# A change to a kernel

A Trainium2 kernel in raw Bass. Each change is traced through the code before it is run; then its result is given, and at the end why.

## The inputs

From the reference program:

~~~python
kernel_name = 'mk_gnn_resnorm_d2_gnn_r8_77a32c'
~~~

The reference program's inputs, by name, type and shape:

~~~text
x: float32 [6250, 128]
src: int32 [200000]
dst: int32 [200000]
edge_attr_128: float32 [200000, 128]
L0_gnn_msg_W1: float32 [384, 128]
L0_gnn_msg_b1: float32 [128]
L0_gnn_msg_W2: float32 [128, 128]
L0_gnn_msg_b2: float32 [128]
L0_gnn_upd_W1: float32 [256, 128]
L0_gnn_upd_b1: float32 [128]
L0_gnn_upd_W2: float32 [128, 128]
L0_gnn_upd_b2: float32 [128]
L0_gnn_ln_gamma: float32 [128]
L0_gnn_ln_beta: float32 [128]
L1_gnn_W1: float32 [256, 128]
L1_gnn_b1: float32 [128]
L1_gnn_W2: float32 [128, 128]
L1_gnn_b2: float32 [128]
~~~

## The kernel

This version passes the check below. Parts that the changes do not touch are left out, as marked.

~~~python
import numpy as np
import concourse.bass as bass
from concourse import mybir
from contextlib import ExitStack
F32, BF16, F16, I32 = mybir.dt.float32, mybir.dt.bfloat16, mybir.dt.float16, mybir.dt.int32
ALU = mybir.AluOpType
ACT = mybir.ActivationFunctionType
AX = mybir.AxisListType
N_NODES, N_EDGES, D = 6250, 200000, 128
P = 128
QT, GQ = 4, 7
GT = QT * GQ
GE = GT * P
GROUPS = -(-N_EDGES // GE)
TILES = GROUPS * GT
QUADS = GROUPS * GQ
EP = TILES * P
NB = -(-N_NODES // P)
NP_ = NB * P
NW = NP_ + P
# ... lines 21 to 33 left out
CQ, RE = 2, 3
CE = CQ * QT * P
UB, LAST_B, FINE = 4, 46, 28
SLACK = 40
# ... lines 38 to 43 stand in the diff
CLEARED = 96
CH = 7
CHUNKS = NB // CH
PARTS = [(0, 13), (13, 25), (25, 37), (37, NB)]
CN = CH * P
HN = CN // 2
# ... lines 50 to 61 left out
def plan_visits(units):
    done, visits, s = [0] * GROUPS, [], 0
    while sum(done) < GROUPS * NB:
        ready = max([hi for lo, hi, s0 in units if s0 + U_LEN <= s], default=0)
        zeroed = max([hi for lo, hi, s0 in units if s0 + 1 <= s], default=0)
# ... lines 67 to 105 left out
    slot, before, offset, pieces, landed, used, late = {}, {}, {}, {}, {}, {}, 0
# ... lines 107 to 127 left out
    at, last = {}, 0
    for s in sorted(VISITS_AT):
        last = max(last, s - (AHEAD if s >= QUADS + AHEAD + LEAD else LEAD), -1 if BEFORE[s] is None else BEFORE[s])
# ... lines 131 to 134 left out
    bank, freed, last = [], [], [None, None]
# ... lines 136 to 156 left out
def bass_gnn_two_layers(nc, x_nm, xT, eT, src_pt, dst_pt, src_row, dst_row, dst_first, dst_last,
                        mW1, mb1, mW2, mb2, uW1, ub1, uW2, ub2, gamma, beta, W1, b1, W2, b2, out,
                        force_general=False):
    def dram(name, shape, dt):
        return nc.dram_tensor(name, shape, dt).ap()
    P_d = dram("P_d", (NP_, D), F32)
# ... lines 163 to 170 left out
    with ExitStack() as top:
        def sem(name, ctx=top):
            return ctx.enter_context(nc.semaphore(name))
        def sb(name, shape, dt=F32, ctx=top):
            return ctx.enter_context(nc.sbuf_tensor(name, shape, dt))
        sumT = sb("sumT", [P, NW])
        deg = sb("deg", [P, NW])
        flag = sb("flag", [1, 1], I32)
        offs = sb("offs", [1, QUADS], I32)
        gbase = sb("gbase", [1, GROUPS], I32)
        ident = sb("ident", [P, P])
# ... lines 182 to 188 left out
        iotaK = [sb(f"iotaK{j}", [P, KR, A2 * w // KR + 2], F16) for j, (w0, w) in enumerate(WIN)]
        wc = sb("wc", [P, D])
        eps_col = sb("eps_col", [P, 1])
        biases = [sb(f"bias{k}", [BK, D], BF16) for k in range(3)]
        rdeg_in = sem("rdeg_in")
        w1, w2, b1_sb, b2bc = sb("l1_w1", [P, 2, D]), sb("l1_w2", [P, D]), sb("l1_b1", [P, 1]), sb("l1_b2", [P, D])
        l1_in = sem("l1_in")
# ... lines 196 to 209 stand in the diff
            names = locals()
            edges = run_parts(nc, (build_prepare, build_edges), ("", ""), lambda n: sem(n, both), names)
        unused = edges["fast_only"]
        with ExitStack() as ctx:
            build_nodes(nc, ctx, lambda n: unused.pop() if unused else sem(n, ctx), lambda n, s, d=F32: sb(n, s, d, ctx), locals())
def run_parts(nc, builders, prefixes, sem, v):
    parts = []
    for build, prefix in zip(builders, prefixes):
        with ExitStack() as ctx:
            parts.append(build(nc, ctx, sem, lambda n, s, d=F32: ctx.enter_context(nc.sbuf_tensor(prefix + n, s, d)), v))
# ... lines 220 to 242 left out
def build_prepare(nc, ctx, sem, sb, v):
    P_d, Q_d, rel_d = v["P_d"], v["Q_d"], v["rel_d"]
    pid_i, pid, ident, identb, iota = v["pid_i"], v["pid"], v["ident"], v["identb"], v["iota"]
    flag, offs, gbase, pidq = v["flag"], v["offs"], v["gbase"], v["pidq"]
    zrow, onesb = v["zrow"], v["onesb"]
# ... lines 248 to 278 stand in the diff
    st_q = [sem(f"st_q{i}") for i in range(QR)]
    zeroed = sem("zeroed")
    def sync(sp):
        sp.dma_start(wab[:], v["mW1"][0:2 * D, :].rearrange("(c k) n -> k c n", c=2)).then_inc(w_in, 16)
# ... lines 283 to 294 stand in the diff
            sp.dma_start(v["ub1_sb"][:], v["ub1"].rearrange("(n a) -> n a", a=1)).then_inc(u_in, 16)
        for to, a in ((v["ub2bc"], v["ub2"]), (v["gbc"], v["gamma"]), (v["bbc"], v["beta"])):
            sp.dma_start(to[:], a.partition_broadcast(P)).then_inc(u_in, 16)
        sp.wait_ge(made, 6)
        sp.dma_start(Q_d[NP_:NW, :], zeros[:]).then_inc(st_z, 16)
        for c in range(CHUNKS):
# ... lines 301 to 309 stand in the diff
                sp.wait_ge(rel_ready, 1)
                for k in range(2):
                    sp.dma_start(rel_d.rearrange("(g k c) -> k g c", k=2, c=RC)[k], relR[k * GROUPS:(k + 1) * GROUPS, :]).then_inc(st_r, 16)
            if c == 5:
                sp.wait_ge(st_r, 32)
                for i in range(RE):
                    sp.dma_start(v["rel_c"][i][:], rel_d[i * CE:(i + 1) * CE].partition_broadcast(KQ)).then_inc(v["r_in"][i], 16)
    def gpsimd(pool):
        pool.iota(pid_i[:], [[0, 1]], base=0, channel_multiplier=1).then_inc(made, 1)
        pool.iota(iota[:], [[1, P]], base=0, channel_multiplier=0, allow_small_or_imprecise_dtypes=True).then_inc(made, 1)
        pool.memset(ident[:], 0.0).then_inc(made, 1)
        pool.memset(identb[:], 0.0).then_inc(made, 1)
        pool.memset(zeros[:], 0.0).then_inc(made, 1)
# ... lines 323 to 326 left out
        pool.iota(first_i[:], [[0, 1]], base=0, channel_multiplier=GE * N_NODES // N_EDGES).then_inc(made, 1)
# ... lines 328 to 333 left out
        for t, (w0, w) in zip(iotaK, WIN):
            n = A2 * w // KR
            pool.iota(t[:, :, 0:n], [[n, KR], [1, n]], base=w0, **wide).then_inc(made, 1)
        pool.wait_ge(made, 10)
        for m in (ident, identb):
            pool.affine_select(out=m[:], in_=m[:], compare_op=ALU.not_equal, fill=1.0, base=0,
                               pattern=[[-1, P]], channel_multiplier=1).then_inc(made, 1)
        pool.wait_ge(s_in, 16)
        for c in range(GT):
# ... lines 343 to 385 stand in the diff
                act.dma_start(RB_i[k * GROUPS:(k + 1) * GROUPS, :],
                              firsts[0:TILES].rearrange("(g t) -> g t", t=GT)[:, 0:1]).then_inc(r_in, 16)
        act.dma_start(F_i[:], bass.AP(firsts.tensor, firsts.offset, [[GT, GROUPS], [1, GT + 1]])).then_inc(t_in, 16)
# ... lines 389 to 398 stand in the diff
        def first_part(c):
            act.wait_ge(qf_out, c + 1)
            if c >= QR:
                act.wait_ge(st_q[c % QR], 16 * (c // QR))
            nc.scalar.activation(Qst[c % QR][:, :, 0, :], qf[c % 2][:], ACT.Copy).then_inc(q1_out, 1)
# ... lines 404 to 428 stand in the diff
            n[0] += 1
            ins.then_inc(dv, 1)
            dve.wait_ge(dv, n[0])
        V = nc.vector
# ... lines 433 to 443 stand in the diff
            Fq = q3(F)[:, :, 0:1].broadcast_to([GROUPS, GQ, QT])
            V.tensor_tensor(q3(dF[:]), q3(F), Fq, ALU.subtract)
            link(V.tensor_tensor(q3(dL[:]), q3(L_i[:]), Fq, ALU.subtract))
            for j, (w0, w) in enumerate(WIN):
                V.tensor_scalar(q3(bad[:, 0, :])[:, :, j], q3(dF[:])[:, :, j], float(w0), None, ALU.is_lt)
                V.tensor_scalar(q3(bad[:, 1, :])[:, :, j], q3(dL[:])[:, :, j], float(w0 + w - 1), None, ALU.is_gt)
            last = V.tensor_tensor(bad[:, 2, :], F_i[:, 1:GT + 1], F, ALU.is_le)
            link(last)
            off = q3(F)[:, :, 0]
            V.tensor_tensor(dF[:, 0:GQ], off, F_i[:, 0:1].broadcast_to([GROUPS, GQ]), ALU.subtract)
            dve.wait_ge(made, 6)
            V.tensor_tensor(dF[:, GQ:GQ + 1], F_i[:, 0:1], first_i[0:GROUPS, :], ALU.subtract)
            V.tensor_tensor(dL[:, 1:GQ], off[:, 1:GQ], off[:, 0:GQ - 1], ALU.subtract)
            link(V.tensor_tensor(dL[:, GQ:GQ + 1], L_i[:, GT - 1:GT], F_i[:, 0:1], ALU.subtract))
            V.tensor_scalar(bad[:, 3, 1:GQ], dL[:, 1:GQ], float(W0 - 1), None, ALU.is_gt)
            V.tensor_tensor(dL[:, 2 * GQ:3 * GQ], q3(L_i[:])[:, :, QT - 1], F_i[:, 0:1].broadcast_to([GROUPS, GQ]),
                            ALU.subtract).then_inc(dv, 1)
            n[0] += 1
            dve.wait_ge(dv, n[0])
            for q in range(GQ):
                V.tensor_scalar(bad[:, 5, q:q + 1], dF[:, q:q + 1], float(NLO[q]), None, ALU.is_lt)
                V.tensor_scalar(bad[:, 5, GQ + q:GQ + q + 1], dL[:, 2 * GQ + q:2 * GQ + q + 1], float(NLO[q] + WN - 1), None,
                                ALU.is_gt)
            V.tensor_scalar(bad[:, 4, 0:1], dL[:, GQ:GQ + 1], float(GW - 1), None, ALU.is_gt)
            V.tensor_scalar(bad[:, 4, 3:4], dF[:, GQ:GQ + 1], float(SLACK), None, ALU.is_gt)
# ... lines 469 to 475 stand in the diff
            link(V.tensor_scalar(offs[:], orow[:], 0.0, float(LASTQ), ALU.max, ALU.min))
            V.tensor_scalar(gbase[:], F1[:, :, 0], 0.0, float(NP_ - 1), ALU.max, ALU.min)
        dve.wait_ge(made, 1)
        link(V.tensor_scalar(pid_i[:], pid_i[:], 171.0, None, ALU.mult))
        link(V.tensor_scalar(pid_i[:], pid_i[:], 9, None, ALU.arith_shift_right))
# ... lines 481 to 497 stand in the diff
                dve.wait_ge(q1_out, c + 1)
                if c >= 2:
                    dve.wait_ge(q3_out, c - 1)
                V.tensor_tensor(qr[c % 2][:], qf[c % 2][:], Qst[c % QR][:, :, 0, :], ALU.subtract).then_inc(r_out, 1)
            if i >= 2:
# ... lines 503 to 518 stand in the diff
        for i in range(PR):
            eng.wait_ge(st_p[i], 16 * len(range(i, CHUNKS, PR)))
    def banks_read(eng):
        eng.wait_ge(weights_ready, 1)
# ... lines 523 to 529 stand in the diff
    iotaL, iotaN, iotaK = v["iotaL"], v["iotaN"], v["iotaK"]
    sumT, deg, eps_col, biases, u_in = v["sumT"], v["deg"], v["eps_col"], v["biases"], v["u_in"]
    gath, src_i, g_in = v["gath"], v["src_i"], v["g_in"]
    eT_c, rel_c, wab = v["eT_c"], v["rel_c"], v["wab"]
    u1a, wagg, bagg, u2, ub1, ub2bc, gbc, bbc = (v[n] for n in ("u1a", "wagg", "bagg", "u2", "ub1_sb", "ub2bc", "gbc", "bbc"))
    ps_pre = [ctx.enter_context(nc.psum_tensor(f"ps_pre{k}", [P, QT * D], F32)) for k in range(2)]
    ps_cnt = ctx.enter_context(nc.psum_tensor("ps_cnt", [P, 2, 512], F32))
    ps_sum = ctx.enter_context(nc.psum_tensor("ps_sum", [P, 512], F32))
    ps_l1 = [ctx.enter_context(nc.psum_tensor(f"ps_l1{k}", [P, 512], F32)) for k in range(2)]
# ... lines 539 to 546 left out
    with ExitStack() as shared:
        gen = general_path(nc, shared, lambda n: next(either), lambda n, s, d=F32: shared.enter_context(nc.sbuf_tensor(n, s, d)),
# ... lines 549 to 565 left out
    first_i = [v["first_i0"], sb("first_i1", [P, GT], I32)]
# ... lines 567 to 570 left out
    blk_i, low_i = sb("blk_i", [P, GT], I32), sb("low_i", [P, GT], I32)
# ... lines 572 to 578 left out
    pre = [sb(f"pre{k}", [P, QT * D]) for k in range(2)]
# ... lines 580 to 585 left out
    xT_l = [gath[:, i, :] for i in range(GQ)] + [xT_u]
    x_l = [t[:, UB * D:2 * UB * D] for t in eT_c] + [t[:].rearrange("p t n -> p (t n)") for t in h] + [
        hT_u, z_u[:].rearrange("p j n -> p (j n)"), xT1_u]
    hT_l, z_l = pre, [t[:, 0:UB * D] for t in eT_c]
    ps_h, ps_y = ps_pre, [ps_cnt[:, k, :] for k in range(2)]
# ... lines 591 to 597 stand in the diff
    turn_mm, turned = v["turn_mm"], v["turned"]
    nodes = sem("nodes")
# ... lines 600 to 602 left out
    pre_add, silu, cnt_copy = sem("pre_add"), sem("silu"), sem("cnt_copy")
    carried = sem("carried")
    changed = sem("sums_changed")
    dv = sem("key_parts")
# ... lines 607 to 623 left out
        lo, hi = LAST_UNITS[w]
        return slice(lo * P, hi * P), hi - lo
# ... lines 626 to 631 stand in the diff
            sp.dma_start(Qw[g % 2][:, 0, :], bass.AP(first.tensor, first.offset, [[D, KQ], [1, D]])).then_inc(q_in[g % 2], 16)
            sp.dma_start(Qw[g % 2][:, 1:GQ, :], bass.AP(rest.tensor, rest.offset, [[D, KQ], [3 * D * (NLO[2] - NLO[1]), GQ - 1],
# ... lines 634 to 640 stand in the diff
        def load_visits(s):
            r = SLOT[s]
            if BEFORE[s] is not None:
                sp.wait_ge(l1_mm, VISITS_AT[BEFORE[s]][-1] + 1)
            if r >= RA:
                sp.wait_ge(cnt_mm, NQ)
            if r >= RA + 2:
                sp.wait_ge(c_out[(r - RA - 2) // 3], 16 * len(PARTS) * (GROUPS // 2))
# ... lines 649 to 692 left out
        def fast():
            load_q(0)
            load_ids(1)
            v["table_stored"](sp)
            for s in range(ENDQ):
                g, q = divmod(s, GQ)
                if q == 1 and 1 <= g < GROUPS - 1:
                    sp.wait_ge(sum_mm, g * GQ)
                    load_ids(g + 1)
                unit_loads(s)
                unit_degrees(s)
# ... lines 704 to 709 stand in the diff
            sp.wait_ge(dg_io, 64 * len(UNITS))
            for r in range(RZ):
                sp.wait_ge(l_out[r], 16 * len(range(r, len(LAST_UNITS), RZ)))
        def general(sp):
            for i in range(RE):
                sp.wait_ge(r_in[i], 16)
# ... lines 716 to 723 stand in the diff
        def load_last(w):
            cols, n = last_columns(w)
            r = w % RL
            if w == 0:
                pool.wait_ge(pre_add, NQ)
                pool.wait_ge(sum_mm, NQ)
            u = next(u for u, (b0, b1, s0) in enumerate(UNITS) if LAST_UNITS[w][1] <= b1)
# ... lines 731 to 736 left out
                pool.wait_ge(l_z, w - RL + 1)
            pool.dma_start(xT_l[r][:, 0:n * P], v["x1T_d"][:, cols]).then_inc(l_xT_in[r], 16)
# ... lines 739 to 755 stand in the diff
                cols, n = last_columns(w)
                pool.wait_ge(changed, CHANGE["visit", LAST_VISIT[w]])
                pool.wait_ge(dg_io, 64 * (1 + next(u for u, (b0, b1, s0) in enumerate(UNITS) if LAST_UNITS[w][1] <= b1)))
# ... lines 759 to 772 stand in the diff
            Fq = first_i[k][:].rearrange("p (q t) -> p q t", t=QT)[:, :, 0:1].broadcast_to([P, GQ, QT])
# ... lines 774 to 781 stand in the diff
            for j, (w0, w) in enumerate(WIN):
# ... lines 783 to 788 stand in the diff
        def expand(s):
            c, o = s // CQ, (s % CQ) * QT * P
            if s % CQ == 0:
                dve.wait_ge(r_in[c % RE], 16 * (c // RE + 1))
            if s >= 2:
                dve.wait_ge(pre_mm, s - 1)
            V.tensor_scalar(nodeE[s % 2][:], rel_c[c % RE][:, o:o + QT * P], pidq[0:KQ, s % GQ:s % GQ + 1], None, ALU.is_equal).then_inc(nodes, 1)
# ... lines 796 to 805 left out
        def add(s):
            g, q = divmod(s, GQ)
            dve.wait_ge(pre_mm, s + 1)
            if s >= 2:
                dve.wait_ge(silu, s - 1)
# ... lines 811 to 818 stand in the diff
            if g >= 1:
                dve.wait_ge(changed, CHANGE["sums", g] - 1)
            V.tensor_tensor(sumT[:, bass.ds(base, P)], ps_sum[:, 0:P], sumT[:, bass.ds(base, P)], ALU.add)
            V.tensor_tensor(deg[0:1, bass.ds(base, P)], ps_sum[0:1, P:2 * P], deg[0:1, bass.ds(base, P)],
                            ALU.add).then_inc(changed, 1)
# ... lines 824 to 835 left out
        def add_visits(s):
# ... lines 837 to 839 left out
            for i, base in zip(ids, bases):
                dve.wait_ge(changed, CHANGE["visit", i] - 1)
                V.tensor_tensor(sumT[:, bass.ds(base, GW)], l1_part(i), sumT[:, bass.ds(base, GW)],
                                ALU.add).then_inc(changed, 1)
# ... lines 844 to 862 left out
        def link(ins):
            parts[0] += 1
            ins.then_inc(u_dv, 1)
            dve.wait_ge(u_dv, parts[0])
# ... lines 867 to 955 left out
        def fast():
# ... lines 957 to 962 left out
            for s in range(ENDQ):
# ... lines 964 to 978 left out
                if g + 1 < GROUPS and q == 2:
                    make_keys(g + 1)
                if g + 1 < GROUPS and q == 5:
# ... lines 982 to 988 stand in the diff
        T = nc.tensor
        def turn(s):
            pe.wait_ge(g_in[s], 16 * QT)
            if s >= 2:
                pe.wait_ge(turned, s - 1)
            for t in range(QT):
                last = T.matmul(ps_l1[s % 2][:, t * P:(t + 1) * P], gath[:, s, t * D:(t + 1) * D], ident[:], is_transpose=True,
                                start=True, stop=True)
            last.then_inc(turn_mm, 1)
        def products(s):
            g, q = divmod(s, GQ)
# ... lines 1000 to 1008 stand in the diff
                pe.wait_ge(pre_add, s - 1)
            for t in range(QT):
                e0 = ((s % CQ) * QT + t) * P
                o = ps_pre[x][:, t * D:(t + 1) * D]
# ... lines 1013 to 1018 stand in the diff
            g, q = divmod(s, GQ)
            x = s % 2
# ... lines 1021 to 1023 left out
            for b in range(2):
                o = ps_cnt[:, b, 0:AB * W0].rearrange("p (a d) -> p a d", d=W0)
                for j, (w0, w) in enumerate(WIN):
# ... lines 1027 to 1104 left out
        def last_step(w, k):
            if k == 0:
# ... lines 1107 to 1118 left out
                T.matmul(o, w1[:, 1, :], sumT[:, cols], start=False, stop=True).then_inc(l_hidden, 1)
# ... lines 1120 to 1131 left out
        def fast():
            products(0)
            count(0)
            for s in range(ENDQ):
# ... lines 1136 to 1142 left out
                for w, k in LAST_AT.get(s, ()):
                    last_step(w, k)
                if s < NQ:
# ... lines 1146 to 1152 stand in the diff
        def copy_counts(s, off, off_next):
            g, q = divmod(s, GQ)
            k, x = g % 2, s % 2
# ... lines 1156 to 1158 left out
            A.activation(counts[k][:].rearrange("p (b a) d -> p b a d", b=2)[:, :, :, bass.ds(off, W0)],
                         ps_cnt[:, :, 0:AB * W0].rearrange("p b (a d) -> p b a d", d=W0),
                         ACT.Copy).then_inc(cnt_copy, 1)
            if q < GQ - 1 and s + 1 < NQ:
                act.wait_ge(cnt_copy, s + 1)
                A.activation(carry[1 - x][:].unsqueeze(2), counts[k][:, :, bass.ds(off_next, 1)],
                             ACT.Copy).then_inc(carried, 1)
        def turn(s):
            act.wait_ge(turn_mm, s + 1)
            A.activation(gath[:, s, :], ps_l1[s % 2][:], ACT.Copy).then_inc(turned, 1)
        def load_chunk_of(s):
            c = s // CQ + RE
            if s % CQ == CQ - 1 and c < QUADS // CQ and s < NQ:
                act.wait_ge(nodes, s + 1)
                act.dma_start(rel_c[c % RE][:], v["rel_d"][c * CE:(c + 1) * CE].partition_broadcast(KQ)).then_inc(r_in[c % RE], 16)
                act.wait_ge(pre_mm, s + 1)
                act.dma_start(eT_c[c % RE][:], v["eT"][:, c * CE:(c + 1) * CE]).then_inc(e_in[c % RE], 16)
        def store(g, part):
            lo, hi = PARTS[part]
            act.wait_ge(cnt_copy, min(g * GQ + GQ, NQ))
# ... lines 1179 to 1265 left out
        def fast():
# ... lines 1267 to 1269 left out
            for s in range(ENDQ):
                if s < NQ:
# ... lines 1272 to 1274 left out
                    if s % GQ < GQ - 1 and s + 1 < NQ:
# ... lines 1276 to 1280 left out
                if 1 <= s % GQ <= len(PARTS) and 1 <= s // GQ <= GROUPS:
                    store(s // GQ - 1, s % GQ - 1)
# ... lines 1283 to 1294 stand in the diff
        return
# ... lines 1296 to 1301 stand in the diff
    L = f"{layer}"
    src_c, dst_c = sb("g_src" + L, [P, 1], I32), sb("g_dst" + L, [P, 1], I32)
    dst_r = sb("g_dst_r" + L, [P, P], I32)
    same = sb("g_same" + L, [P, P])
    before = sb("g_before" + L, [P, P])
    tmp = sb("g_tmp" + L, [P, P])
    dup = sb("g_dup" + L, [P, 1])
    row_to = sb("g_row_to" + L, [P, 1], I32)
# ... lines 1310 to 1320 left out
    turn, done = sem("g_turn" + L), sem("g_done" + L)
    DVE_STEPS = 7
    def sync(sp):
# ... lines 1324 to 1328 left out
        sp.wait_ge(zr, 16 * (NW // P + layer))
        with sp.Fori(0, TILES) as t:
            sp.wait_ge(done, t + 1)
# ... lines 1332 to 1341 left out
    def gpsimd(pool):
# ... lines 1343 to 1348 left out
        table = v["P_d"] if layer == 0 else v["x1_d"]
# ... lines 1350 to 1369 left out
        V = nc.vector
# ... lines 1371 to 1373 left out
            def link(ins):
                k[0] += 1
                ins.then_inc(vm, 1)
                dve.wait_ge(vm, DVE_STEPS * t + k[0])
# ... lines 1378 to 1411 left out
    def tensor(pe):
        T = nc.tensor
        with pe.Fori(0, TILES) as t:
            if layer == 0:
                pe.wait_ge(ld["e"], 16 * (t + 1))
                T.matmul(ps_a[:, 0:D], e_buf[:, 0:P], wc[:], start=True, stop=True).then_inc(pm, 1)
# ... lines 1418 to 1422 left out
        with pe.Fori(0, NB) as b:
            pe.wait_ge(bk, 16 * (b + 1))
            T.matmul(ps_a[:, 0:P], back[:, 0:D], ident[:], is_transpose=True, start=True, stop=True)
            T.matmul(ps_a[0:1, P:2 * P], back[:, D:SW], ident[:], start=True, stop=True).then_inc(pm, 1)
            pe.wait_ge(bc, b + 2)
    return dict(sync=sync, gpsimd=gpsimd, vector=vector, scalar=scalar, tensor=tensor, bc=bc)
def build_nodes(nc, ctx, sem, sb, v):
# ... lines 1430 to 1433 left out
    for build, prefix in ((update_0, "u0_"), (sums_1, ""), (update_1, "")):
        with ExitStack() as part:
            parts.append(build(nc, part, sem, lambda n, s, d=F32: part.enter_context(nc.sbuf_tensor(prefix + n, s, d)), v))
            v = {**v, **parts[-1]}
    def program(name, eng):
# ... lines 1439 to 1445 stand in the diff
            program("sync", sp)
        @block.tensor
# ... lines 1448 to 1470 left out
        last = V.bn_stats(st[:, j % CH, :], z[:, j, :])
    link(last)
    for j in range(c * CH, (c + 1) * CH):
        last = V.bn_aggr(mv[:, j, :], st[:, j % CH, :])
# ... lines 1475 to 1480 left out
def update_0(nc, ctx, sem, sb, v):
    sumT, deg, ident = v["sumT"], v["deg"], v["ident"]
    x1, x1T = v["x1"], v["x1T"]
    u1a, wagg, bagg, u2, ub1, ub2bc, gbc, bbc = (v[n] for n in ("u1a", "wagg", "bagg", "u2", "ub1_sb", "ub2bc", "gbc", "bbc"))
# ... lines 1485 to 1504 left out
    stat1, x_norm, t_mm, t_cp, dv, dg_ready = (sem(f"u0_{n}") for n in ("stat1", "x_norm", "t_mm", "t_cp", "dv", "dg_ready"))
# ... lines 1506 to 1524 left out
    def transpose(pe, c):
# ... lines 1526 to 1529 left out
        for j in range(CH):
            last = T.matmul(ps_t[:, j // 4, (j % 4) * D:(j % 4 + 1) * D], x1[:, c * CH + j, :], ident[:],
                            is_transpose=True, start=True, stop=True)
# ... lines 1533 to 1605 left out
        V = nc.vector
        n = [0]
        def link(ins):
            n[0] += 1
            ins.then_inc(dv, 1)
            dve.wait_ge(dv, n[0])
# ... lines 1612 to 1645 left out
def sums_1(nc, ctx, sem, sb, v):
    ps = [ctx.enter_context(nc.psum_tensor(f"ps_n{i}", [P, 512], F32)) for i in range(2)]
    gen = general_path(nc, ctx, sem, sb, v, 1, None, ps[0], ps[1])
    def settled(eng):
        for done in (v["x_norm"], v["t_cp"]):
# ... lines 1651 to 1673 left out
def update_1(nc, ctx, sem, sb, v):
    sumT, rdeg = v["sumT"], v["deg"]
# ... lines 1676 to 1683 left out
    dv, scaled, h_mm, h_act, y_mm, z_add, var_ok, sd_ok, stat, normed, stored = (
        sem(f"u1_{n}") for n in ("dv", "scaled", "h_mm", "h_act", "y_mm", "z_add", "var_ok", "sd_ok", "stat", "normed",
                                 "stored"))
# ... lines 1687 to 1744 left out
        V = nc.vector
        n = [0]
        def link(ins):
            n[0] += 1
            ins.then_inc(dv, 1)
            dve.wait_ge(dv, n[0])
# ... lines 1751 to 1768 left out
def kernel(x, src, dst, edge_attr_128, L0_gnn_msg_W1, L0_gnn_msg_b1, L0_gnn_msg_W2, L0_gnn_msg_b2, L0_gnn_upd_W1,
# ... lines 1770 to 1777 left out
    eT = np.zeros((D, EP), e.dtype)
# ... lines 1779 to 1800 left out
~~~

## The check

Each version is built for the chip and then run in the instruction-level simulator with its race detector on. The run must end, and the outputs must be finite and agree with the reference within bounds. A version can fail by a data race, a semaphore race, a deadlock, NaN or inf, wrong values, a read of memory that it has not written, or a refusal by the build. The simulator fills memory that was never written with NaN and refuses most reads of bytes that still belong to an earlier tile.

## Change 1, to the kernel above

~~~diff
--- before.py
+++ after.py
@@ -38,6 +38,7 @@
 U_LEN = 9
 VB, RA, RT, LEAD, AHEAD = 14, 4, 12, 4, 10
 RL, RZ = 8, 3
+GS, RS = 9, 3
 NQ = -(-(-(-N_EDGES // P)) // QT)
 FULL = -(-N_EDGES // P)
 LASTQ = P - W0
@@ -196,14 +197,15 @@
         u1a, wagg, bagg, u2 = sb("u1a", [P, D]), sb("wagg", [P, D]), sb("bagg", [1, D]), sb("u2", [P, D])
         ub1_sb, ub2bc, gbc, bbc = sb("ub1_sb", [P, 1]), sb("ub2bc", [P, D]), sb("gbc", [P, D]), sb("bbc", [P, D])
         with ExitStack() as both:
-            gath = sb("gath", [P, GQ, QT * D], F32, both)
-            src_i = [sb(f"src_i{k}", [P, GT], I32, both) for k in range(2)]
+            gath = sb("gath", [P, GS, QT * D], F32, both)
+            src_i = [sb(f"src_i{k}", [P, GT], I32, both) for k in range(RS)]
             eT_c = [sb(f"eT_c{i}", [P, CE], F32, both) for i in range(RE)]
             rel_c = [sb(f"rel_c{i}", [KQ, CE], BF16, both) for i in range(RE)]
             r_in = [sem(f"r_in{i}", both) for i in range(RE)]
             wab = sb("wab", [P, 2, D], F32, both)
             dst_i0, first_i0 = sb("dst_i0", [P, GT], I32, both), sb("first_i0", [P, GT], I32, both)
-            g_in = [sem(f"g_in{q}") for q in range(GQ)]
+            g_in = [sem(f"g_in{r}") for r in range(GS)]
+            src1_in = sem("src1_in")
             turn_mm, turned = sem("turn_mm"), sem("turned")
             e_in = [sem(f"e_in{i}") for i in range(RE)]
             i_in = [sem(f"i_in{k}") for k in range(2)]
@@ -248,31 +250,33 @@
     iotaL, iotaN, iotaK = v["iotaL"], v["iotaN"], v["iotaK"]
     wab = v["wab"]
     xT_sb = sb("xT_sb", [P, NP_])
-    PR, QR = 4, 4
+    PR, QR, GAP = 4, 4, 700
     Pst = [sb(f"Pst{i}", [P, CH, D]) for i in range(PR)]
-    mw2, mw2T, u1b, mb2c = sb("mw2", [P, D]), sb("mw2T", [P, D]), sb("u1b", [P, D]), sb("mb2c", [P, 1])
+    mb2c, bad1, ones_col = sb("mb2c", [P, 1]), sb("bad1", [P, 2]), sb("ones_col", [P, 1])
+    RP, RC = 2 * GROUPS, GE // 2
+    first_i, RB_i = sb("first_i", [P, 1], I32), sb("RB_i", [RP, 1], I32)
+    sb("gap0", [P, 1])
+    Qst = [sb(f"Qst{i}", [P, CH, 3, D], BF16) for i in range(2)]
+    mw2, mw2T, u1b = sb("mw2", [P, D]), sb("mw2T", [P, D]), sb("u1b", [P, D])
     b1bc = sb("b1bc", [P, D])
-    RP, RC = 2 * GROUPS, GE // 2
-    R_i, RB_i, relR = sb("R_i", [RP, RC + 1], I32), sb("RB_i", [RP, 1], I32), sb("relR", [RP, RC], BF16)
+    R_i, relR = sb("R_i", [RP, RC + 1], I32), sb("relR", [RP, RC], BF16)
     falls = sb("falls", [RP, RC], BF16)
     F_i, L_i = sb("F_i", [GROUPS, GT + 1], I32), sb("L_i", [GROUPS, GT], I32)
     F1_i = sb("F1_i", [1, TILES], I32)
     dF, dL = sb("dF", [GROUPS, GT]), sb("dL", [GROUPS, GT])
     bad = sb("bad", [GROUPS, 6, GT])
-    bad1 = sb("bad1", [P, 2])
-    ones_col = sb("ones_col", [P, 1])
-    first_i = sb("first_i", [P, 1], I32)
     orow = sb("orow", [1, QUADS])
     qf = [sb(f"qf{i}", [P, CH, D]) for i in range(2)]
     qr = [sb(f"qr{i}", [P, CH, D]) for i in range(2)]
-    Qst = [sb(f"Qst{i}", [P, CH, 3, D], BF16) for i in range(QR)]
+    sb("gap1", [P, GAP])
+    Qst += [sb(f"Qst{i}", [P, CH, 3, D], BF16) for i in range(2, QR)]
     zeros = sb("zeros", [P, 3 * D], BF16)
-    ps_p, ps_q = ([ctx.enter_context(nc.psum_tensor(f"ps_{n}{i}", [P, 8, D], F32)) for i in range(2)] for n in "pq")
+    ps_pq = [ctx.enter_context(nc.psum_tensor(f"ps_pq{i}", [P, 8, 2 * D], F32)) for i in range(2)]
     w_in, b_in, t_in, r_in, s_in = sem("w_in"), sem("b_in"), sem("t_in"), sem("rows_in"), sem("s_in")
     u_in, wt, flag_ready, weights_ready = sem("u_in"), sem("wt"), sem("flag_ready"), sem("weights_ready")
     x_in = [sem(f"x_in{i}") for i in range(CHUNKS)]
-    made, dv, p_mm, q_mm, p_out, q1_out, q2_out, r_out, q3_out, qf_out = (
-        sem(n) for n in ("made", "dv", "p_mm", "q_mm", "p_out", "q1_out", "q2_out", "r_out", "q3_out", "qf_out"))
+    made, dv, pq_mm, p_out, q1_out, q2_out, r_out, q3_out, qf_out = (
+        sem(n) for n in ("made", "dv", "pq_mm", "p_out", "q1_out", "q2_out", "r_out", "q3_out", "qf_out"))
     rel_ready, bad_ready, bad_sum, st_z, st_r = (
         sem(n) for n in ("rel_ready", "bad_ready", "bad_sum", "st_z", "st_r"))
     st_p = [sem(f"st_p{i}") for i in range(PR)]
@@ -283,12 +287,11 @@
         sp.dma_start(b1bc[:], v["mb1"].partition_broadcast(P)).then_inc(b_in, 16)
         for c in range(CHUNKS):
             sp.dma_start(xT_sb[:, c * CN:(c + 1) * CN], v["xT"][:, c * CN:(c + 1) * CN]).then_inc(x_in[c], 16)
-        sp.dma_start(v["wc"][:], v["mW1"][2 * D:3 * D, :]).then_inc(u_in, 16)
         rows = v["dst_row"]
         for k in range(2):
             sp.dma_start(R_i[k * GROUPS:(k + 1) * GROUPS, :],
                          bass.AP(rows.tensor, rows.offset + k * RC, [[GE, GROUPS], [1, RC + 1]])).then_inc(r_in, 16)
-        for to, a in ((mw2, v["mW2"]), (v["u1a"], v["uW1"][0:D, :]), (u1b, v["uW1"][D:2 * D, :]), (v["u2"], v["uW2"])):
+        for to, a in ((v["wc"], v["mW1"][2 * D:3 * D, :]), (mw2, v["mW2"]), (v["u1a"], v["uW1"][0:D, :]), (u1b, v["uW1"][D:2 * D, :]), (v["u2"], v["uW2"])):
             sp.dma_start(to[:], a).then_inc(u_in, 16)
         with nc.allow_non_contiguous_dma(reason="one word for each partition"):
             sp.dma_start(mb2c[:], v["mb2"].rearrange("(n a) -> n a", a=1)).then_inc(u_in, 16)
@@ -301,9 +304,10 @@
             sp.wait_ge(q3_out, c + 1)
             sp.dma_start(Q_d[c * CN:(c + 1) * CN, :].rearrange("(p j) n -> p j n", j=CH),
                          Qst[c % QR][:].rearrange("p j t n -> p j (t n)")).then_inc(st_q[c % QR], 16)
+            if c in (1, 3, 6):
+                i = (1, 3, 6).index(c)
+                sp.dma_start(v["eT_c"][i][:], v["eT"][:, i * CE:(i + 1) * CE]).then_inc(v["e_in"][i], 16)
             if c == 1:
-                for i in range(RE):
-                    sp.dma_start(v["eT_c"][i][:], v["eT"][:, i * CE:(i + 1) * CE]).then_inc(v["e_in"][i], 16)
                 sp.dma_start(v["dst_i0"][:], v["dst_pt"][:, 0:GT]).then_inc(v["i_in"][0], 16)
                 sp.dma_start(v["first_i0"][:], v["dst_first"][0:GT].partition_broadcast(P)).then_inc(v["i_in"][0], 16)
             if c == 3:
@@ -343,43 +347,44 @@
             q, t = divmod(c, QT)
             pool.indirect_dma_start(v["gath"][:, q, t * D:(t + 1) * D], None, v["x_nm"],
                                     bass.IndirectOffsetOnAxis(ap=v["src_i"][0][:, c:c + 1], axis=0)).then_inc(v["g_in"][q], 16)
+        pool.wait_ge(v["src1_in"], 16)
+        table_stored(pool)
+        for c in range((GS - GQ) * QT):
+            q, t = divmod(c, QT)
+            pool.indirect_dma_start(v["gath"][:, GQ + q, t * D:(t + 1) * D], None, P_d,
+                                    bass.IndirectOffsetOnAxis(ap=v["src_i"][1][:, c:c + 1], axis=0)).then_inc(v["g_in"][GQ + q], 16)
     def tensor(pe):
         pe.wait_ge(w_in, 16)
-        def table(c, half):
-            ps, done, free = ((ps_p, p_mm, p_out), (ps_q, q_mm, qf_out))[half]
+        for c in range(CHUNKS):
             pe.wait_ge(x_in[c], 16)
             if c >= 2:
-                pe.wait_ge(free, c - 1)
+                pe.wait_ge(p_out, c - 1)
             for j in range(CH):
                 nodes = xT_sb[:, c * CN:(c + 1) * CN].rearrange("k (p j) -> k j p", j=CH)[:, j, :]
-                last = nc.tensor.matmul(ps[c % 2][:, j, :], nodes, wab[:, half, :], start=True, stop=True)
-            last.then_inc(done, 1)
-        for c in range(CHUNKS):
-            table(c, 1)
+                last = nc.tensor.matmul(ps_pq[c % 2][:, j, :], nodes, wab[:].rearrange("k c n -> k (c n)"), start=True, stop=True)
+            last.then_inc(pq_mm, 1)
         pe.wait_ge(u_in, 160)
         pe.wait_ge(made, 12)
-        for c in range(CHUNKS):
-            table(c, 0)
-            if c == 0:
-                pe.wait_ge(qf_out, CHUNKS)
-                nc.tensor.matmul(ps_q[1][:, 0, :], mw2[:], ident[:], is_transpose=True, start=True, stop=True).then_inc(wt, 1)
-            if c == 2:
-                pe.wait_ge(wt, 2)
-                nc.tensor.matmul(ps_q[1][:, 1, :], mw2T[:], u1b[:], start=True, stop=True)
-                nc.tensor.matmul(ps_q[1][0:1, 2, :], mb2c[:], u1b[:], start=True, stop=True).then_inc(wt, 1)
-            if c == 5:
-                pe.wait_ge(bad_ready, 1)
-                for k in range(2):
-                    last = nc.tensor.matmul(ps_q[0][0:1, 0, 0:1], bad1[:, k:k + 1], ones_col[:], start=(k == 0), stop=(k == 1))
-                last.then_inc(bad_sum, 1)
-                for s in range(2):
-                    pe.wait_ge(v["g_in"][s], 16 * QT)
-                    for t in range(QT):
-                        last = nc.tensor.matmul(ps_q[s][:, QT + t, :], v["gath"][:, s, t * D:(t + 1) * D], ident[:],
-                                                is_transpose=True, start=True, stop=True)
-                    last.then_inc(v["turn_mm"], 1)
+        pe.wait_ge(p_out, CHUNKS - 1)
+        nc.tensor.matmul(ps_pq[1][:, 0, 0:D], mw2[:], ident[:], is_transpose=True, start=True, stop=True).then_inc(wt, 1)
+        for s in (1, 0):
+            if s == 0:
+                pe.wait_ge(p_out, CHUNKS)
+            pe.wait_ge(v["g_in"][s], 16 * QT)
+            for t in range(QT):
+                last = nc.tensor.matmul(ps_pq[s][:, 4 + t // 2, t % 2 * D:(t % 2 + 1) * D], v["gath"][:, s, t * D:(t + 1) * D], ident[:],
+                                        is_transpose=True, start=True, stop=True)
+            last.then_inc(v["turn_mm"], 1)
+        pe.wait_ge(wt, 2)
+        nc.tensor.matmul(ps_pq[1][:, 2, 0:D], mw2T[:], u1b[:], start=True, stop=True)
+        nc.tensor.matmul(ps_pq[1][0:1, 2, D:2 * D], mb2c[:], u1b[:], start=True, stop=True).then_inc(wt, 1)
+        pe.wait_ge(bad_ready, 1)
+        for k in range(2):
+            last = nc.tensor.matmul(ps_pq[0][0:1, 0, 0:1], bad1[:, k:k + 1], ones_col[:], start=(k == 0), stop=(k == 1))
+        last.then_inc(bad_sum, 1)
     def scalar(act):
         act.dma_start(v["src_i"][0][:], v["src_pt"][:, 0:GT]).then_inc(s_in, 16)
+        act.dma_start(v["src_i"][1][:], v["src_pt"][:, GT:2 * GT]).then_inc(v["src1_in"], 16)
         firsts, lasts = v["dst_first"], v["dst_last"]
         with nc.allow_non_contiguous_dma(reason="one word for each group"):
             for k in range(2):
@@ -389,10 +394,10 @@
         act.dma_start(L_i[:], lasts.rearrange("(g t) -> g t", t=GT)).then_inc(t_in, 16)
         act.dma_start(F1_i[:], firsts[0:TILES].rearrange("(a t) -> a t", a=1)).then_inc(t_in, 16)
         def copy_p(c):
-            act.wait_ge(p_mm, c + 1)
+            act.wait_ge(qf_out, c + 1)
             if c >= PR:
                 act.wait_ge(st_p[c % PR], 16 * (c // PR))
-            nc.scalar.activation(Pst[c % PR][:], ps_p[c % 2][:, 0:CH, :], ACT.Copy).then_inc(p_out, 1)
+            nc.scalar.activation(Pst[c % PR][:], ps_pq[c % 2][:, 0:CH, 0:D], ACT.Copy).then_inc(p_out, 1)
             act.wait_ge(p_out, c + 1)
             act.dma_start(P_d[c * CN:(c + 1) * CN, :].rearrange("(p j) n -> p j n", j=CH),
                           Pst[c % PR][:]).then_inc(st_p[c % PR], 16)
@@ -404,25 +409,23 @@
         def second_part(c):
             act.wait_ge(r_out, c + 1)
             nc.scalar.activation(Qst[c % QR][:, :, 1, :], qr[c % 2][:], ACT.Copy).then_inc(q2_out, 1)
+        act.wait_ge(made, 5)
+        nc.scalar.activation(v["sumT"][:].rearrange("p (a n) -> p a n", n=P), zeros[:, 0:P].unsqueeze(1).broadcast_to([P, NW // P, P]),
+                             ACT.Copy).then_inc(zeroed, 1)
         for c in range(CHUNKS + 1):
             if c < CHUNKS:
+                copy_p(c)
                 first_part(c)
             if c >= 1:
                 second_part(c - 1)
-        for c in range(CHUNKS):
-            copy_p(c)
-            if c == 0:
-                act.wait_ge(wt, 1)
-                nc.scalar.activation(mw2T[:], ps_q[1][:, 0, :], ACT.Copy).then_inc(wt, 1)
-            if c == 2:
-                act.wait_ge(wt, 3)
-                nc.scalar.activation(v["wagg"][:], ps_q[1][:, 1, :], ACT.Copy)
-                nc.scalar.activation(v["bagg"][:], ps_q[1][0:1, 2, :], ACT.Copy).then_inc(weights_ready, 1)
-            if c == 5:
-                for s in range(2):
-                    act.wait_ge(v["turn_mm"], s + 1)
-                    nc.scalar.activation(v["gath"][:, s, :], ps_q[s][:, QT:2 * QT, :].rearrange("p j n -> p (j n)"),
-                                         ACT.Copy).then_inc(v["turned"], 1)
+        act.wait_ge(wt, 1)
+        nc.scalar.activation(mw2T[:], ps_pq[1][:, 0, 0:D], ACT.Copy).then_inc(wt, 1)
+        for k, s in enumerate((1, 0)):
+            act.wait_ge(v["turn_mm"], k + 1)
+            nc.scalar.activation(v["gath"][:, s, :], ps_pq[s][:, 4:6, :].rearrange("p j n -> p (j n)"), ACT.Copy).then_inc(v["turned"], 1)
+        act.wait_ge(wt, 3)
+        nc.scalar.activation(v["wagg"][:], ps_pq[1][:, 2, 0:D], ACT.Copy)
+        nc.scalar.activation(v["bagg"][:], ps_pq[1][0:1, 2, D:2 * D], ACT.Copy).then_inc(weights_ready, 1)
     def vector(dve):
         n = [0]
         def link(ins):
@@ -433,11 +436,12 @@
         def relative_rows():
             dve.wait_ge(r_in, 64)
             V.tensor_tensor(relR[:], R_i[:, 0:RC], RB_i[:, 0:1].broadcast_to([RP, RC]), ALU.subtract).then_inc(rel_ready, 1)
+        def orders():
+            link(V.tensor_tensor(falls[:], R_i[:, 0:RC], R_i[:, 1:RC + 1], ALU.is_gt))
+            V.reduce_sum(bad1[0:RP, 0:1], falls[:], AX.X).then_inc(bad_ready, 1)
         def checks():
             link(V.memset(bad1[:], 0.0))
             V.memset(bad[:], 0.0)
-            link(V.tensor_tensor(falls[:], R_i[:, 0:RC], R_i[:, 1:RC + 1], ALU.is_gt))
-            V.reduce_sum(bad1[0:RP, 0:1], falls[:], AX.X)
             dve.wait_ge(t_in, 48)
             F = F_i[:, 0:GT]
             q3 = lambda t: t.rearrange("p (q t) -> p q t", t=QT)
@@ -469,7 +473,7 @@
             V.tensor_scalar(bad[:, 4, 4:5], dF[:, GQ:GQ + 1], float(-SLACK), None, ALU.is_lt)
             V.tensor_scalar(bad[:, 4, 1:2], dF[:, GQ - 1:GQ], float(LASTQ), None, ALU.is_gt)
             link(V.tensor_scalar(bad[:, 4, 2:3], dF[:, GQ - 1:GQ], float(CLEARED - W0), None, ALU.is_lt))
-            V.reduce_sum(bad1[0:GROUPS, 1:2], bad[:].rearrange("p a t -> p (a t)"), AX.X).then_inc(bad_ready, 1)
+            V.reduce_sum(bad1[0:GROUPS, 1:2], bad[:].rearrange("p a t -> p (a t)"), AX.X)
             F1 = F1_i[:].rearrange("p (g q t) -> p g q t", q=GQ, t=QT)[:, :, :, 0]
             link(V.tensor_tensor(orow[:].rearrange("p (g q) -> p g q", q=GQ), F1,
                                  F1[:, :, 0:1].broadcast_to([1, GROUPS, GQ]), ALU.subtract))
@@ -481,17 +485,19 @@
         link(V.tensor_copy(pid[:], pid_i[:]))
         for q in range(GQ):
             V.tensor_scalar(pidq[:, q:q + 1], pid[:], float(NLO[q]), None, ALU.add)
-        V.memset(v["sumT"][:], 0.0)
+        checks()
         V.memset(v["deg"][0:1, :], 0.0).then_inc(zeroed, 1)
         dve.wait_ge(b_in, 16)
         for i in range(CHUNKS + 2):
             if i == 4:
                 relative_rows()
+            if i == 6:
+                orders()
             if i < CHUNKS:
-                dve.wait_ge(q_mm, i + 1)
+                dve.wait_ge(pq_mm, i + 1)
                 if i >= 2:
                     dve.wait_ge(r_out, i - 1)
-                V.tensor_tensor(qf[i % 2][:], ps_q[i % 2][:, 0:CH, :],
+                V.tensor_tensor(qf[i % 2][:], ps_pq[i % 2][:, 0:CH, D:2 * D],
                                 b1bc[:].unsqueeze(1).broadcast_to([P, CH, D]), ALU.add).then_inc(qf_out, 1)
             if 1 <= i <= CHUNKS:
                 c = i - 1
@@ -503,16 +509,18 @@
                 c = i - 2
                 dve.wait_ge(q2_out, c + 1)
                 V.tensor_tensor(Qst[c % QR][:, :, 2, :], qr[c % 2][:], Qst[c % QR][:, :, 1, :], ALU.subtract).then_inc(q3_out, 1)
-        checks()
         dve.wait_ge(bad_sum, 1)
-        V.tensor_scalar(flag[:], ps_q[0][0:1, 0, 0:1], 1.0, None, ALU.min).then_inc(flag_ready, 1)
+        V.tensor_scalar(flag[:], ps_pq[0][0:1, 0, 0:1], 1.0, None, ALU.min).then_inc(flag_ready, 1)
     def settled(eng):
         eng.wait_ge(made, 12)
-        eng.wait_ge(zeroed, 1)
+        eng.wait_ge(zeroed, 2)
         eng.wait_ge(s_in, 16)
         eng.wait_ge(flag_ready, 1)
         eng.wait_ge(st_z, 16)
         eng.wait_ge(st_r, 32)
+    def chunk_stored(eng, c):
+        eng.wait_ge(st_q[c % QR], 16 * (c // QR + 1))
+    def rows_stored(eng):
         for i in range(QR):
             eng.wait_ge(st_q[i], 16 * len(range(i, CHUNKS, QR)))
     def table_stored(eng):
@@ -523,7 +531,7 @@
         eng.wait_ge(p_out, CHUNKS)
         eng.wait_ge(qf_out, CHUNKS)
     return dict(sync=sync, tensor=tensor, scalar=scalar, gpsimd=gpsimd, vector=vector, settled=settled, table_stored=table_stored,
-                banks_read=banks_read, u_in=u_in)
+                chunk_stored=chunk_stored, rows_stored=rows_stored, banks_read=banks_read, u_in=u_in)
 def build_edges(nc, ctx, sem, sb, v):
     flag, offs, gbase, force_general = v["flag"], v["offs"], v["gbase"], v["force_general"]
     pidq, ident, identb, iota, wc = v["pidq"], v["ident"], v["identb"], v["iota"], v["wc"]
@@ -591,7 +599,7 @@
     w1, w2, b1_sb, b2bc = v["w1"], v["w2"], v["b1_sb"], v["b2bc"]
     zrow, onesb = v["zrow"], v["onesb"]
     e_in, i_in, r_in = v["e_in"], v["i_in"], v["r_in"]
-    s_in = [sem(f"s_in{k}") for k in range(2)]
+    s_in = [sem(f"s_in{k}") for k in range(RS)]
     q_in = [sem(f"q_in{k}") for k in range(2)]
     c_out = [sem(f"c_out{k}") for k in range(2)]
     prepared = sem("prepared")
@@ -626,6 +634,8 @@
     def sync(sp):
         v["settled"](sp)
         def load_q(g):
+            for c in range(0 if g == 0 else min((112 * g + SLACK + 13) // CN + 1, CHUNKS), min((112 * g + SLACK + 125) // CN + 1, CHUNKS)):
+                v["chunk_stored"](sp, c)
             base = sp.value_load(gbase[0:1, g:g + 1], min_val=0, max_val=NP_ - 1)
             first = v["Q_d"][bass.ds(base, WN), :]
             rest = v["Q_d"][bass.ds(base + NLO[1], WN), :]
@@ -634,7 +644,8 @@
                                                                                 [1, D]])).then_inc(q_in[g % 2], 16)
         def load_ids(g):
             k = g % 2
-            sp.dma_start(src_i[k][:], v["src_pt"][:, g * GT:(g + 1) * GT]).then_inc(s_in[k], 16)
+            if g + 1 < GROUPS:
+                sp.dma_start(src_i[(g + 1) % RS][:], v["src_pt"][:, (g + 1) * GT:(g + 2) * GT]).then_inc(s_in[(g + 1) % RS], 16)
             sp.dma_start(dst_i[k][:], v["dst_pt"][:, g * GT:(g + 1) * GT]).then_inc(i_in[k], 16)
             sp.dma_start(first_i[k][:], v["dst_first"][g * GT:(g + 1) * GT].partition_broadcast(P)).then_inc(i_in[k], 16)
             load_q(g)
@@ -704,6 +715,7 @@
                 for visited in LOADS_AT.get(s, ()):
                     load_visits(visited)
                 if s == GQ:
+                    v["rows_stored"](sp)
                     load_weights(nc, sp, v)
             for k in range(2):
                 sp.wait_ge(c_out[k], 16 * len(PARTS) * (GROUPS // 2))
@@ -716,8 +728,10 @@
                 sp.wait_ge(e_in[i], 16)
             sp.wait_ge(i_in[0], 32)
             sp.wait_ge(v["turned"], 2)
+            for r in range(GQ, GS):
+                sp.wait_ge(g_in[r], 16 * QT)
             gen["sync"](sp)
-        fork(sp, flag, fast, general, force_general)
+        fork(sp, flag, fast, v["rows_stored"], general, force_general)
     def gpsimd(pool):
         v["settled"](pool)
         v["table_stored"](pool)
@@ -739,17 +753,17 @@
             pool.dma_start(x_l[r].rearrange("p (j n) -> p j n", n=D)[:, 0:n, :],
                            v["x1_d"][cols, :].rearrange("(j p) n -> p j n", p=P)).then_inc(l_x_in[r], 16)
         def fast():
-            for g in range(1, GROUPS):
-                pool.wait_ge(s_in[g % 2], 16 * ((g + 1) // 2))
-                for q in range(GQ):
-                    pool.wait_ge(pre_add, (g - 1) * GQ + q + 1)
-                    for t in range(QT):
-                        c = q * QT + t
-                        if g * GT + c >= FULL:
-                            continue
-                        pool.indirect_dma_start(
-                            gath[:, q, t * D:(t + 1) * D], None, v["P_d"],
-                            bass.IndirectOffsetOnAxis(ap=src_i[g % 2][:, c:c + 1], axis=0)).then_inc(g_in[q], 16)
+            for s in range(GS, NQ):
+                g, q = divmod(s, GQ)
+                r = s % GS
+                if q == 0:
+                    pool.wait_ge(s_in[g % RS], 16 * (g // RS + (g % RS == 2)))
+                pool.wait_ge(pre_add, s - GS + 1)
+                for t in range(min(QT, FULL - s * QT)):
+                    c = q * QT + t
+                    pool.indirect_dma_start(
+                        gath[:, r, t * D:(t + 1) * D], None, v["P_d"],
+                        bass.IndirectOffsetOnAxis(ap=src_i[g % RS][:, c:c + 1], axis=0)).then_inc(g_in[r], 16)
             for w in range(RL):
                 load_last(w)
             for w in range(len(LAST_UNITS)):
@@ -759,14 +773,16 @@
                 nc.gpsimd.tensor_tensor(sumT[:, cols], sumT[:, cols], deg[:, cols], ALU.mult).then_inc(l_mean, 1)
                 if w >= 2 and w + RL - 2 < len(LAST_UNITS):
                     load_last(w + RL - 2)
-        fork(pool, flag, fast, gen["gpsimd"], force_general)
+        fork(pool, flag, fast, v["rows_stored"], gen["gpsimd"], force_general)
     def vector(dve):
         v["settled"](dve)
         V = nc.vector
         def make_keys(g):
             k = g % 2
-            if g > 0:
-                dve.wait_ge(s_in[k], 16 * ((g + 1) // 2))
+            if g == 1:
+                dve.wait_ge(v["src1_in"], 16)
+            if g > 1:
+                dve.wait_ge(s_in[g % RS], 16 * (g // RS + (g % RS == 2)))
             dve.wait_ge(i_in[k], 32 * (g // 2 + 1))
             D3 = dst_i[k][:]
             Fg = first_i[k][:, 0:1].broadcast_to([P, GT])
@@ -774,8 +790,8 @@
             V.tensor_tensor(rel_g[k][:], D3, Fg, ALU.subtract)
             V.tensor_tensor(rel_q[:].rearrange("p (q t) -> p q t", t=QT), D3.rearrange("p (q t) -> p q t", t=QT),
                             Fq, ALU.subtract)
-            V.tensor_scalar(blk_i[:], src_i[k][:], 7, None, ALU.arith_shift_right)
-            V.tensor_scalar(low_i[:], src_i[k][:], P - 1, None, ALU.bitwise_and).then_inc(dv, 1)
+            V.tensor_scalar(blk_i[:], src_i[g % RS][:], 7, None, ALU.arith_shift_right)
+            V.tensor_scalar(low_i[:], src_i[g % RS][:], P - 1, None, ALU.bitwise_and).then_inc(dv, 1)
             dve.wait_ge(dv, g + 1)
             V.tensor_copy(low[k][:], low_i[:])
             kq, bq, rq = (t[:].rearrange("p (q t) -> p q t", t=QT) for t in (key[k], blk_i, rel_q))
@@ -783,6 +799,8 @@
                 last = V.scalar_tensor_tensor(kq[:, :, j], bq[:, :, j], float(w), rq[:, :, j], ALU.mult, ALU.add)
             last.then_inc(keyed, 1)
         def clear(g):
+            if g == 1:
+                v["rows_stored"](dve)
             if g >= 2:
                 dve.wait_ge(c_out[g % 2], 16 * len(PARTS) * (g // 2))
             V.memset(counts[g % 2][:, :, CLEARED if (g + 1) * GQ <= NQ else 0:P], 0.0).then_inc(prepared, 1)
@@ -811,8 +829,8 @@
             if s < GQ:
                 V.tensor_copy(pre[s % 2][:], ps_pre[s % 2][:]).then_inc(pre_add, 1)
                 return
-            dve.wait_ge(g_in[q], 16 * (QT * g + min(QT, FULL - s * QT)))
-            V.tensor_tensor(pre[s % 2][:], ps_pre[s % 2][:], gath[:, q, :], ALU.add).then_inc(pre_add, 1)
+            dve.wait_ge(g_in[s % GS], 16 * (QT * (s // GS) + min(QT, FULL - s * QT)))
+            V.tensor_tensor(pre[s % 2][:], ps_pre[s % 2][:], gath[:, s % GS, :], ALU.add).then_inc(pre_add, 1)
         def add_sums(g):
             base = dve.value_load(gbase[0:1, g:g + 1], min_val=0, max_val=NP_ - 1)
             dve.wait_ge(sum_mm, min((g + 1) * GQ, NQ))
@@ -982,7 +1000,7 @@
                     clear(g + 1)
                 for w, k in LAST_AT.get(s, ()):
                     last_step(w, k)
-        fork(dve, flag, fast, gen["vector"], force_general)
+        fork(dve, flag, fast, v["rows_stored"], gen["vector"], force_general)
     def tensor(pe):
         v["settled"](pe)
         v["banks_read"](pe)
@@ -1000,9 +1018,6 @@
             c, x = s // CQ, s % 2
             if s % CQ == 0:
                 pe.wait_ge(e_in[c % RE], 16 * (c // RE + 1))
-            if q == 0:
-                pe.wait_ge(q_in[g % 2], 32 * (g // 2 + 1))
-            pe.wait_ge(nodes, s + 1)
             if s < GQ:
                 pe.wait_ge(turned, s + 1)
             if s >= 2:
@@ -1013,6 +1028,10 @@
                 T.matmul(o, eT_c[c % RE][:, e0:e0 + P], wc[:], start=True, stop=False)
                 if s < GQ:
                     T.matmul(o, gath[:, s, t * P:(t + 1) * P], wab[:, 0, :], start=False, stop=False)
+                if t == 0 and q == 0:
+                    pe.wait_ge(q_in[g % 2], 32 * (g // 2 + 1))
+                if t == 0:
+                    pe.wait_ge(nodes, s + 1)
                 last = T.matmul(o, nodeE[x][:, t * P:(t + 1) * P], Qw[g % 2][:, q, :], start=False, stop=True)
             last.then_inc(pre_mm, 1)
         def count(s):
@@ -1146,7 +1165,7 @@
                     sums(s)
                 if s + 1 < NQ:
                     count(s + 1)
-        fork(pe, flag, fast, gen["tensor"], force_general)
+        fork(pe, flag, fast, v["rows_stored"], gen["tensor"], force_general)
     def scalar(act):
         v["settled"](act)
         A = nc.scalar
@@ -1283,12 +1302,12 @@
                 unit_step(s)
                 for w, k in LAST_AT.get(s, ()):
                     last_step(w, k)
-        fork(act, flag, fast, gen["scalar"], force_general)
+        fork(act, flag, fast, v["rows_stored"], gen["scalar"], force_general)
     fast_only = [*s_in, *q_in, *c_out, prepared, nodes, onehots, keyed, far, near, pre_mm, cnt_mm, sum_mm, pre_add, silu, cnt_copy, carried,
                  changed, dv, *a_in, *l_xT_in, *l_x_in, *l_out, l_mean, l_hidden, l_relu, l_y, l_z, l_var, l_sd, l_rs, l_norm,
                  l_dv, dg_io, dg_ready, bias_part, bias_ready]
     return dict(sync=sync, tensor=tensor, scalar=scalar, gpsimd=gpsimd, vector=vector, fast_only=fast_only)
-def fork(eng, flag, fast, general, force_general):
+def fork(eng, flag, fast, ready, general, force_general):
     bad = eng.value_load(flag[0:1, 0:1], min_val=0, max_val=1)
     if force_general is None:
         fast()
@@ -1296,6 +1315,7 @@
     with eng.If(bad == (2 if force_general else 0)):
         fast()
     with eng.Else():
+        ready(eng)
         general(eng)
 def general_path(nc, ctx, sem, sb, v, layer, e_buf, ps_a, ps_b):
     ident, wc, acc_d = v["ident"], v["wc"], v["acc_d"]
@@ -1439,7 +1459,7 @@
         def general(eng):
             for part in parts:
                 part[name](eng)
-        fork(eng, v["flag"], lambda: eng.nop(), general, v["force_general"])
+        fork(eng, v["flag"], lambda: eng.nop(), lambda e: None, general, v["force_general"])
     with nc.Block() as block:
         @block.sync
         def _(sp):
~~~

### Trace

1. Hunks in order.
 - Constants GS, RS = 9, 3.
 - `gath` gains two slots and `src_i` a third. `g_in` is indexed by slot, and `src1_in` is new.
 - Prepare's SBUF order changes: `Qst[0:2]` moves forward, and gap0 and gap1 are added. `ps_pq` replaces `ps_p` and `ps_q`; `pq_mm` replaces two semaphores.
 - On sync, `wc` moves and the `eT_c` loads spread over c = 1, 3, 6.
 - Pool gathers two quads of group 1 early.
 - PE computes both tables in one matmul, and its tail is reordered.
 - ACT zeroes `sumT`, interleaves `copy_p`, and turns slots in the order 1, 0.
 - On DVE, `orders()` splits from `checks()`, which moves early.
 - `settled` drops st_q; `chunk_stored` and `rows_stored` are new, and `fork` gains `ready`.
 - In edges: `load_q`, `load_ids`, the gather loop, `make_keys`, `clear`, `add`, and the waits in `products`.

2. PSUM shape. One `ps_pq` is 8 x 256 x 4 = 8192 bytes, four banks; two make the 16 KiB. Row j is 1 KiB, so each 256-column output stays inside one bank. Rows 0 and 1 share a bank and both use start=True, but each is a complete group, so cleared bits spoil nothing. `wab` flattened gives columns 0:D for P and D:2D for Q, as the two readers take them.

3. Do DVE and ACT meet in a bank? DVE reads chunk c and increments qf_out; `copy_p(c)` has `act.wait_ge(qf_out, c + 1)`. PE writes chunk c after `pe.wait_ge(p_out, c - 1)`: chunk 2 needs p_out 1, that is `copy_p(0)`; chunk 6 needs 5, that is `copy_p(4)`. The chain is ordered.

4. Can the interleaved loop lock? At c=0 ACT needs qf_out 1, which DVE gives at i=0. `second_part(0)`, after `first_part(1)`, needs r_out 1. DVE gives qf_out 2 and then, on q1_out 1, r_out 1, both at i=1. At i=2 DVE waits q2_out 1, which ACT gives at its c=1. The last trip, i=8, waits q2_out 7 from ACT's c=7. Before the loop ACT waits `made` 5, given by Pool's fifth printed increment, the zeros memset, and `checks` waits for t_in 48 from three ACT loads issued first. It runs through.

5. PE's tail. p_out 6 frees ps_pq[1] (chunk 5). The transpose of mw2 goes to row 0, bank 0. The slot 1 turn goes to rows 4 and 5, bank 2, while ACT may read bank 0. p_out 7 frees ps_pq[0] for slot 0, also bank 2 there. After wt 2, row 2 (bank 1) is written; bad_sum uses bank 0 of ps_pq[0]. No bank is shared between a writer and a concurrent reader. wt runs 1 (PE), 2 (ACT), 3 (PE). u_in stays ten loads, 160.

6. Turn order is 1, 0, yet `products(0)` waits only `turned` 1: can slot 0 be read early? PE first runs `banks_read`, with `eng.wait_ge(weights_ready, 1)`. That increment rides on the `bagg` activation, issued after both `gath` copies, and the Trainium skill's PSUM page calls ScalarE's queue strict FIFO. Both turns precede it.

7. Flag and zeroing. `bad_ready` now comes from `orders` at i=6, after `checks` wrote column 1 and after `relative_rows` waited r_in 64. The link waits in between retire the earlier reduction. `bad1` is zeroed in `checks` first. `sumT` takes 50 x 128 = 6400 columns from the zeros row, and `settled` demands zeroed 2, one from each engine.

8. Slots. Prepare fills 0..6 from group 0, then 7 and 8 from P_d after `src1_in` and `table_stored`. Edges start at s=9, r=0, with pre_add 1, so slot 0's use is over. `add(7)` waits 16*(0+4)=64; `add(9)` 128; `add(16)` on slot 7, 128. FULL=1563, NQ=391: `add(390)`, slot 3, waits 16*(172+3), and the gather issues three tiles. Counts agree.

9. Index slots. `load_ids(1)` fetches group 2 into slot 2; group 3 takes slot 0 and needs 16*(3//3)=16; group 2 needs 16*(0+1); group 55 in slot 1 needs 16*18, and groups 4..55 give 18 loads. Group 1 is covered by src1_in on Pool and DVE. Is slot 0 overwritten too soon? `load_ids(2)` follows `sum_mm` 7, so group 0's pre_adds and gathers are done; in general `load_ids(g+1)` overwrites group g-1 after sum_mm 7g. That closes it.

10. Q_d reads without full st_q. `load_q(0)` waits chunk 0. Rows reach 112g+40+125 by the loop's own bound; 112*55+165=6325 gives all seven chunks, and rows above 6272 have st_z. The lower end, +13, is the previous group's upper end (112 less). The definitions of NLO and WN are left out, but the load uses partition step D over KQ rows, consistent with a window ending at 125. st_q[0] reaching 16 can only be chunk 0, as chunk 4 waits for it before refilling the slot.

11. The in-flight row stores read `Qst` while edges may rewrite those addresses. `Qst[0:2]` sits behind Pst, `Qst[2:4]` behind gap1; DVE waits `rows_stored` in `clear(1)`, the general branch waits in `fork`, and sync waits at s == GQ. Does another edge buffer lie on `Qst` and get written earlier? The edge allocations are largely left out, so the overlap cannot be formed; chunks 5 and 6, in Qst[1] and Qst[2], are the likely ones open at flag time. The gap values point to a placement meant to fit. Pst's position moves equally in both parts.

12. `products` now issues the edge matmul, and the `gath` matmul for s below 7, before `nodes` and `q_in`. Only `nodeE` and `Qw` depend on those waits, and the matmul using them follows. The pre_add guard on `ps_pre` stays ahead. The group merely pauses open.

13. Space: edges grow by 4096+112 bytes and prepare by that plus about 2.8 KiB of gaps; the total cannot be formed. Semaphores grow by three net.

14. Weighing: counts, banks and slots close. The riskiest access is an edge write over `Qst` during its store; the printed line that answers it is `v["rows_stored"](dve)` in `clear`, with the rest resting on unseen placement. The forecast is a pass, with a data race there as the main alternative.

Verdict before the run: it passes the check (chance of passing: 72 in 100).

### Result

The version passed the check.

## Why change 1 passed

A near version failed with a data race:

~~~text
PsumBankConflict: PSUM bank conflict (core 0): DVE READ(ps_pq0) and the earlier Activation READ(ps_pq0) both use PSUM bank 0, partitions 0-31, and nothing orders them: the earlier instruction is Activation instruction #9 and engine DVE is only synchronized with Activation instructions through #0.
Prior Instruction I-23206 : ACT Activation wait:S[pq_mm]>=1 out=[dt.float32@Pst0_set:[[896, 128], [1, 896]]] in=[dt.float32@ps_pq0_set:[[2048, 128], [256, 7], [1, 128]], 0, 1, 0] func=ActivationFunctionType.Copy  update:S[p_out]++1
[cut]
~~~

From that version to this one:

~~~diff
--- before.py
+++ after.py
@@ -360,5 +360,4 @@
             if c >= 2:
                 pe.wait_ge(p_out, c - 1)
-                pe.wait_ge(qf_out, c - 1)
             for j in range(CH):
                 nodes = xT_sb[:, c * CN:(c + 1) * CN].rearrange("k (p j) -> k j p", j=CH)[:, j, :]
@@ -368,10 +367,8 @@
         pe.wait_ge(made, 12)
         pe.wait_ge(p_out, CHUNKS - 1)
-        pe.wait_ge(qf_out, CHUNKS - 1)
         nc.tensor.matmul(ps_pq[1][:, 0, 0:D], mw2[:], ident[:], is_transpose=True, start=True, stop=True).then_inc(wt, 1)
         for s in (1, 0):
             if s == 0:
                 pe.wait_ge(p_out, CHUNKS)
-                pe.wait_ge(qf_out, CHUNKS)
             pe.wait_ge(v["g_in"][s], 16 * QT)
             for t in range(QT):
@@ -398,5 +395,5 @@
         act.dma_start(F1_i[:], firsts[0:TILES].rearrange("(a t) -> a t", a=1)).then_inc(t_in, 16)
         def copy_p(c):
-            act.wait_ge(pq_mm, c + 1)
+            act.wait_ge(qf_out, c + 1)
             if c >= PR:
                 act.wait_ge(st_p[c % PR], 16 * (c // PR))
~~~

The near version broke at the banks of the shared table tile. Each `ps_pq` row now holds the P half and the Q half together, so the ScalarE copy and the VectorE add read the same four banks, in different columns. The PSUM page of the Trainium skill says two engines on one bank and quadrant collide, reads against reads included, even at disjoint columns. The message applies that rule.

In the near version `copy_p` had `act.wait_ge(pq_mm, c + 1)`, and VectorE has `dve.wait_ge(pq_mm, i + 1)`. One matmul increment released both. The message prints the ScalarE side, I-23206, waiting on `pq_mm` >= 1 and reading `ps_pq0`, with the VectorE read unordered against it.

This version has `act.wait_ge(qf_out, c + 1)`. `qf_out` is incremented by the VectorE add itself, so for chunk 0 ScalarE reads only after `qf_out` reaches 1. The next VectorE read of that tile, chunk 2, needs `pq_mm` 3, which the tensor engine gives after `pe.wait_ge(p_out, c - 1)`, that is `p_out` 1, the end of `copy_p(0)`. The order is therefore VectorE, ScalarE, tensor engine, and the deleted `qf_out` waits on the tensor engine are implied by `p_out`.

The trace in hindsight. The forecast was right. Step 3 decided it: it quotes the `qf_out` wait, and its numbers recount, chunk 2 needing `p_out` 1 and chunk 6 needing 5. Step 5 carries the same guard into the tail with `p_out` 6 and 7. 

Step 14 ranked a different access riskiest, an edge write over `Qst` during its store. Step 11 could not close that from the printed lines, since most edge allocations are left out, and "The gap values point to a placement meant to fit" is a guess. Step 10 also leaned on the left-out `NLO` and `WN`, and step 13 formed no space total. The pass settles these doubts for the simulator and the build only; no run on a chip is shown.

To carry over. When two matmul outputs are merged into the same banks of one PSUM tile that two engines evacuate, check that the engines' reads are ordered against each other and not merely against the matmul, since disjoint columns of one bank still collide.
